# A change to a kernel

A Trainium2 kernel in raw Bass. Each change is traced through the code before it is run; then its result is given, and at the end why.

## The inputs

From the reference program:

~~~python
kernel_name = 'mk_sandwich_d2_jaxref_r8_40e147'
~~~

The reference program's inputs, by name, type and shape:

~~~text
L0_attn_x: float32 [2, 1024, 128]
L0_attn_w: float32 [128]
L0_attn_u: float32 [128]
L0_attn_rk: float32 [128]
L0_attn_rv: float32 [128]
L0_attn_rr: float32 [128]
L0_attn_crk: float32 [128]
L0_attn_crr: float32 [128]
L0_attn_Wk: float32 [128, 128]
L0_attn_Wv: float32 [128, 128]
L0_attn_Wr: float32 [128, 128]
L0_attn_Wck: float32 [512, 128]
L0_attn_Wcv: float32 [128, 512]
L0_attn_Wcr: float32 [128, 128]
L0_attn_ln1_g: float32 [128]
L0_attn_ln1_b: float32 [128]
L0_attn_ln2_g: float32 [128]
L0_attn_ln2_b: float32 [128]
L0_ffn_wf: float32 [128, 128]
L0_ffn_uf: float32 [128, 128]
L0_ffn_bf: float32 [128]
L0_ffn_wi: float32 [128, 128]
L0_ffn_ui: float32 [128, 128]
L0_ffn_bi: float32 [128]
L0_ffn_wc: float32 [128, 128]
L0_ffn_uc: float32 [128, 128]
L0_ffn_bc: float32 [128]
L0_ffn_wo: float32 [128, 128]
L0_ffn_uo: float32 [128, 128]
L0_ffn_bo: float32 [128]
L0_ffn_in_c: float32 [128]
L1_attn_Wq: float32 [128, 128]
L1_attn_bq: float32 [128]
L1_attn_Wk: float32 [128, 128]
L1_attn_bk: float32 [128]
L1_attn_Wv: float32 [128, 128]
L1_attn_bv: float32 [128]
L1_attn_Wo: float32 [128, 128]
L1_attn_bo: float32 [128]
L1_ffn_w_router: float32 [8, 128]
L1_ffn_w_gate: float32 [8, 352, 128]
L1_ffn_w_up: float32 [8, 352, 128]
L1_ffn_w_down: float32 [8, 128, 352]
~~~

## The kernel

This version passes the check below. Parts that the changes do not touch are left out, as marked.

~~~python
from contextlib import ExitStack
import concourse.bass as bass
from concourse import mybir
ALU = mybir.AluOpType
ACT = mybir.ActivationFunctionType
AXX = mybir.AxisListType.X
F32 = mybir.dt.float32
BF16 = mybir.dt.bfloat16
I32 = mybir.dt.int32
U32 = mybir.dt.uint32
B, T, C = 2, 1024, 128
P = 128
NT = B * T // P
TB = T // P
CH = 512
NCH = B * T // CH
QPB = T // CH
TPC = CH // P
H, D = 16, 8
HG = 4
NG = H // HG
E, FI = 8, 352
FIP = 384
NF = FIP // P
LN_EPS = 1e-5
NEG = -1e38
SCALE = float(D) ** -0.5
BLOCKS = ["wk", "wv", "wr", "wcr", "wck0", "wck1", "wck2", "wck3", "wcv0", "wcv1", "wcv2", "wcv3", "ident",
          "wf", "wi", "wc", "uf", "ui", "uc", "wo", "uo", "aq", "aqr", "ak", "akr", "av", "ao", "row0"]
VECS = ["w", "u", "rk", "rv", "rr", "crk", "crr", "g1", "b1", "g2", "b2", "bf", "bi", "bc", "in_c",
        "bq", "bqr", "bk", "bkr"] + [f"n{k}" for k in range(8)]
ROWS = ["bo", "bv", "bao"]
Q_PART = (0, 0, 0, 1, 1, 2)
K_PART = (0, 1, 2, 0, 1, 0)
NP6 = len(Q_PART)
STK = D * NP6
NPT = 8
GROUPS = B * NG
UNITS = TB * HG
MROW = 96
def sandwich_kernel(nc, x_in, wt_in, vec_in, rows_in, cos_in, sin_in, wg_in, wu_in, wd_in, wrt_in, out):
    ctx = ExitStack()
    with ctx:
        def sb(name, shape, dt=F32):
            return ctx.enter_context(nc.sbuf_tensor(name, shape, dt))
        sems = {}
        def S(name):
            if name not in sems:
                sems[name] = ctx.enter_context(nc.semaphore(name))
            return sems[name]
        X = sb("X", [P, NT, C])
        XN = sb("XN", [P, NT, C])
        TM = sb("TM", [P, NT, C])
        CT = sb("CT", [P, B * T])
        XS = sb("XS", [P, B, T + 1])
        WT = sb("WT", [P, len(BLOCKS) * P])
        VEC = sb("VEC", [P, len(VECS)])
        ROW = sb("ROW", [P, len(ROWS) * P])
        OMV = sb("OMV", [P, 8])
        WMA = sb("WMA", [P, 8 * P])
        WMB = sb("WMB", [P, 8 * P])
        COS = sb("COS", [P, T])
        SIN = sb("SIN", [P, T])
        WG = sb("WG", [P, E, FI])
        WU = sb("WU", [P, E, FI])
        WD = sb("WD", [P, E, NF, C])
        WRT = sb("WRT", [P, E])
        ST = sb("ST", [P, NT, 6])
        MV = sb("MV", [P, NT, 2])
        RS = sb("RS", [P, NT])
        RS2 = sb("RS2", [P, NT])
        NV = sb("NV", [P, NT])
        NI = sb("NI", [P, NT], I32)
        ND = sb("ND", [P, NT])
        GB0 = sb("GB0", [P, 4])
        ARENA = sb("ARENA", [P, 96 * 256])
        ps01 = [ctx.enter_context(nc.psum_tensor(f"bank{i}", [P, CH], F32)) for i in range(2)]
        PSP = [ctx.enter_context(nc.psum_tensor(f"banks{2 + 2 * i}", [P, 2 * CH], F32)) for i in range(2)]
        ps67 = [ctx.enter_context(nc.psum_tensor(f"bank{6 + i}", [P, CH], F32)) for i in range(2)]
        PS = [p[:, :] for p in PSP]
        bank = [ps01[0][:, :], ps01[1][:, :], PSP[0][:, 0:CH], PSP[0][:, CH:], PSP[1][:, 0:CH], PSP[1][:, CH:],
                ps67[0][:, :], ps67[1][:, :]]
        def blk(name):
            k = BLOCKS.index(name)
            return WT[:, k * P:(k + 1) * P]
        def vec(name):
            k = VECS.index(name)
            return VEC[:, k:k + 1]
        def row(name):
            k = ROWS.index(name)
            return ROW[:, k * P:(k + 1) * P]
        ident = blk("ident")
        def arena(kib, n, dt=F32):
            v = ARENA[:, kib * 256:kib * 256 + n]
            return v
        Kc = [arena(0 + 4 * b, T) for b in range(B)]
        Vc = [arena(8 + 4 * b, T) for b in range(B)]
        SR = [arena(16 + 4 * b, T) for b in range(B)]
        DD = [arena(24 + 4 * b, T) for b in range(B)]
        EA = [arena(32 + 4 * b, T) for b in range(B)]
        EB = [arena(40 + 4 * b, T) for b in range(B)]
        MM = [arena(48 + 5 * b, T + 1) for b in range(B)]
        SS = [arena(58 + 5 * b, T + 1) for b in range(B)]
        AA = [arena(68 + 5 * b, T + 1) for b in range(B)]
        SG = [arena(78 + 4 * b, T) for b in range(B)]
        RL = [arena(86 + 2 * k, CH) for k in range(4)]
        KC = [arena(2 * k, CH) for k in range(8)]
        SCR = [arena(24 + 2 * k, CH) for k in range(2)]
        OUT1 = arena(32, B * T).rearrange("p (i c) -> p i c", c=C)
        FG = [arena(0 + 2 * k, CH) for k in range(4)]
        IGT = [arena(8 + 2 * k, CH) for k in range(4)]
        GG = [arena(16 + 2 * k, CH) for k in range(4)]
        CST = [arena(24 + 4 * k, T) for k in range(2)]
        HH = arena(40, B * T).rearrange("p (i c) -> p i c", c=C)
        VS = ARENA[:, 0:32 * 256].rearrange("p (i h e) -> p i h e", h=H, e=32)
        PT = [arena(32 + 4 * k, T) for k in range(NPT)]
        RT1 = [arena(48 + 2 * k, CH) for k in range(2)]
        RT2 = [arena(52 + 2 * k, CH) for k in range(2)]
        PARTS = [ARENA[:, (56 + 3 * k) * 256:(59 + 3 * k) * 256].bitcast(BF16).rearrange("p (s t) -> p s t", s=3)
                 for k in range(2)]
        QS = ARENA[:, 64 * 256:80 * 256].bitcast(BF16).rearrange("p (s h t) -> p s h t", s=2, h=HG)
        KS = ARENA[:, 80 * 256:96 * 256].bitcast(BF16).rearrange("p (s h t) -> p s h t", s=2, h=HG)
        OT = XN
        OE = XS[:, :, :].rearrange("p b t -> p (b t)")[:, 0:T]
        IDB = sb("IDB", [P, P], BF16)
        MX = sb("MX", [P, HG * TB, QPB])
        MQ = sb("MQ", [P, HG * TB])
        MR = sb("MR", [P, HG * TB])
        M3 = sb("M3", [P, 3, HG * TB], BF16)
        M3T = sb("M3T", [3 * HG * TB, P], BF16)
        RDEN = sb("RDEN", [P, QPB, TPC, HG])
        QD = nc.dram_tensor("q_stacks", (P, NP6, B * T), BF16, kind="Internal").ap()
        KD = nc.dram_tensor("k_stacks", (P, NP6, B * T), BF16, kind="Internal").ap()
        SL = [arena(0 + 2 * k, FI) for k in range(2)]
        HB = [arena(4 + 2 * k, FIP) for k in range(2)]
        HT = [arena(8 + 2 * k, FIP) for k in range(2)]
        YO = arena(12, B * T).rearrange("p (i c) -> p i c", c=C)
        LG = sb("LG", [P, NT, E])
        TOP = sb("TOP", [P, NT, 8])
        TIX = sb("TIX", [P, NT, 8], U32)
        TIF = sb("TIF", [P, NT, 2])
        W12 = sb("W12", [P, NT, 2])
        CMB = sb("CMB", [P, NT, E])
        CM2 = sb("CM2", [P, NT, E])
        def side_work(g):
            at = [[] for _ in range(UNITS)]
            if g + 1 < GROUPS:
                todo = [("scores", g + 1, j, qt, kk) for j in range(HG) for qt in range(TB) for kk in range(QPB)]
                last = 26
                for k, op in enumerate(todo):
                    at[k * last // len(todo)].append(op)
                at[29].append(("maxima", g + 1))
            if g >= 1:
                at[9].append(("output", g - 1, 0))
                at[10].append(("output", g - 1, 1))
            return at
        FIRST_SIDE = [("scores", 0, j, qt, kk) for j in range(HG) for qt in range(TB) for kk in range(QPB)]
        FIRST_SIDE += [("maxima", 0)]
        LAST_SIDE = [("output", GROUPS - 1, 0), ("output", GROUPS - 1, 1)]
# ... lines 160 to 163 left out
            def __init__(self, eng, name):
                self.eng, self.sem, self.n = eng, S(name), 0
            def __call__(self, ins):
                ins.then_inc(self.sem, 1)
                self.n += 1
            def sync(self):
                self.eng.wait_ge(self.sem, self.n)
        @block.sync
        def _(sp):
            xv = x_in.rearrange("b (i p) c -> b p i c", p=P)
            n0 = BLOCKS.index("wf") * P
            sp.dma_start(X[:, 0:TB, :], xv[0]).then_inc(S("x_loaded0"), 16)
            sp.dma_start(VEC[:, :], vec_in).then_inc(S("vec_loaded"), 16)
            sp.dma_start(WT[:, 0:n0], wt_in[:, 0:n0]).then_inc(S("w1_loaded"), 16)
            sp.dma_start(X[:, TB:NT, :], xv[1]).then_inc(S("x_loaded1"), 16)
            sp.dma_start(WT[:, n0:], wt_in[:, n0:]).then_inc(S("w2_loaded"), 16)
            sp.dma_start(ROW[:, :], rows_in).then_inc(S("w2_loaded"), 16)
            sp.dma_start(COS[:, :], cos_in).then_inc(S("rope_loaded"), 16)
            sp.dma_start(SIN[:, :], sin_in).then_inc(S("rope_loaded"), 16)
            sp.dma_start(WG[:, :, :], wg_in).then_inc(S("moe_loaded"), 16)
            sp.dma_start(WU[:, :, :], wu_in).then_inc(S("moe_loaded"), 16)
            sp.dma_start(WD[:, :, :, :], wd_in).then_inc(S("moe_loaded"), 16)
            sp.dma_start(WRT[:, :], wrt_in).then_inc(S("moe_loaded"), 16)
            for n in range(2 * NCH):
                c, side = n // 2, n % 2
                sp.wait_ge(S("parts_ready"), n + 1)
                ts = slice(c * CH, (c + 1) * CH)
                src, dst = PARTS[n % 2], (QD, KD)[side]
                at = 0
                for k in (3, 2, 1):
                    if side == 0:
                        s1 = src[:, 3 - k:4 - k, :].to_broadcast([P, k, CH])
                    else:
                        s1 = src[:, 0:k, :]
                    sp.dma_start(dst[:, at:at + k, ts], s1).then_inc(S(f"parts_stored{n % 2}"), 16)
                    at += k
            def load_stacks(g):
                b, h0, slot = g // NG, g % NG * HG, g % 2
                ts = slice(b * T, (b + 1) * T)
                for dst, src in ((QS, QD), (KS, KD)):
                    v = src.rearrange("(h d) s t -> h (d s) t", d=D)[h0:h0 + HG, :, ts].rearrange("h r t -> r h t")
                    sp.dma_start(dst[0:STK, slot, :, :], v).then_inc(S(f"stacks_loaded{slot}"), 16)
            def place_maxima(g):
                sp.wait_ge(S("side_used"), side_at[("maxima", g)] + 1)
                for k in range(3):
                    dst = QS[MROW + k:MROW + k + 1, g % 2, :, :].rearrange("p h (t q) -> p (h t) q", q=P)
                    sp.dma_start(dst, M3T[k * HG * TB:(k + 1) * HG * TB, :]).then_inc(S("maxima_placed"), 16)
            sp.wait_ge(S("stacks_cleared"), 1)
            for k in range(2):
                sp.wait_ge(S(f"parts_stored{k}"), 48 * NCH)
            load_stacks(0)
            load_stacks(1)
            place_maxima(0)
            for g in range(GROUPS):
                if g + 1 < GROUPS:
                    place_maxima(g + 1)
                if g + 2 < GROUPS:
                    sp.wait_ge(S("scores_filled"), UNITS * (g + 1))
                    load_stacks(g + 2)
            ov = out.rearrange("b (i p) c -> b p i c", p=P)
            for b in range(B):
                sp.wait_ge(S(f"x_done{b}"), 1)
                sp.dma_start(ov[b], X[:, b * TB:(b + 1) * TB, :]).then_inc(S("out_stored"), 16)
            sp.wait_ge(S("out_stored"), 32)
        @block.gpsimd
        def _(pool):
            st = Steps(pool, "pool_steps")
            st(pool.memset(XS[:, :, 0:1], 0.0))
            for b in range(B):
                st(pool.memset(MM[b][:, 0:1], NEG))
                st(pool.memset(SS[b][:, 0:1], 1.0))
                last = pool.memset(AA[b][:, 0:1], 0.0)
                if b == B - 1:
                    last.then_inc(S("scan_starts_set"), 1)
                else:
                    st(last)
            pool.wait_ge(S("vec_loaded"), 16)
            pool.wait_ge(S("w1_loaded"), 16)
            for k, name in enumerate(("rk", "rv", "rr", "crr", "crk")):
                st(pool.tensor_scalar(OMV[:, k:k + 1], vec(name), -1.0, 1.0, ALU.mult, ALU.add))
            st.sync()
            for k, name in enumerate(("rk", "rv", "rr", "crr")):
                pool.tensor_scalar(WMA[:, k * P:(k + 1) * P], WT[:, k * P:(k + 1) * P], vec(name), None, ALU.mult)
                pool.tensor_scalar(WMB[:, k * P:(k + 1) * P], WT[:, k * P:(k + 1) * P], OMV[:, k:k + 1], None,
                                   ALU.mult).then_inc(S("mix_scaled"), 1)
            pool.tensor_scalar(WMA[:, 4 * P:8 * P], WT[:, 4 * P:8 * P], vec("crk"), None, ALU.mult)
            pool.tensor_scalar(WMB[:, 4 * P:8 * P], WT[:, 4 * P:8 * P], OMV[:, 4:5], None,
                               ALU.mult).then_inc(S("mix_scaled"), 1)
            pool.wait_ge(S("w1_loaded"), 16)
            pool.tensor_copy(IDB[:, :], ident).then_inc(S("ident_bf16"), 1)
            pool.wait_ge(S("kc_ready"), 4 * NCH)
            st(pool.memset(ARENA[:, 64 * 256:96 * 256], 0.0))
            st.sync()
            pool.memset(KS[MROW:MROW + 3, :, :, :], 1.0).then_inc(S("stacks_cleared"), 1)
            pool.wait_ge(S("stacks_cleared"), 1)
            pool.wait_ge(S("h_filled"), NCH)
            st(pool.memset(ARENA[:, 0:32 * 256], 0.0))
            st.sync()
            pool.memset(VS[:, :, :, D:D + 1], 1.0).then_inc(S("v_cleared"), 1)
        @block.vector
        def _(dve):
            st = Steps(dve, "dve_steps")
            def stats(tiles, src):
                for i in tiles:
                    st(dve.bn_stats(ST[:, i, :], src(i)))
                st.sync()
                for i in tiles:
                    st(dve.bn_aggr(MV[:, i, :], ST[:, i, :]))
                st.sync()
            def rsqrt(dst, var, tiles):
                lo, hi = tiles[0], tiles[-1] + 1
                v, g, d, y = NV[:, lo:hi], NI[:, lo:hi], ND[:, lo:hi], dst[:, lo:hi]
# ... lines 276 to 288 left out
            def var_of(tiles):
                return MV[:, tiles[0]:tiles[-1] + 1, 1]
            def scaled(tiles, dst, src, r, sem=None):
                for i in tiles:
                    ins = dve.tensor_scalar(dst(i), src(i), MV[:, i, 0:1], r[:, i:i + 1], ALU.subtract, ALU.mult)
                    if sem and i == tiles[-1]:
                        ins.then_inc(S(sem), 1)
                    else:
                        st(ins)
            def tm(i):
                return TM[:, i, :]
            def xt(i):
                return X[:, i, :]
            def add_ln(b, src, nxt):
                tiles = range(b * TB, (b + 1) * TB)
                stats(tiles, src)
                rsqrt(RS, var_of(tiles), tiles)
                scaled(tiles, tm, src, RS)
                st.sync()
                ins = dve.tensor_tensor(X[:, tiles[0]:tiles[-1] + 1, :], X[:, tiles[0]:tiles[-1] + 1, :],
                                        TM[:, tiles[0]:tiles[-1] + 1, :], ALU.add)
                if nxt is None:
                    ins.then_inc(S(f"x_done{b}"), 1)
                    return
                st(ins)
                st.sync()
                stats(tiles, xt)
                rsqrt(RS, var_of(tiles), tiles)
                scaled(tiles, tm, xt, RS, nxt)
# ... lines 318 to 381 left out
            def mix_out(c):
                dve.wait_ge(S("cr_sigmoid"), c + 1)
                dve.wait_ge(S("vc_ready"), c + 1)
                o = OUT1[:, c * TPC:(c + 1) * TPC, :]
                dve.tensor_tensor(o, SCR[c % 2].rearrange("p (i c) -> p i c", c=C),
                                  bank[4 + c % 2][:, :].rearrange("p (i c) -> p i c", c=C), ALU.mult)\
                   .then_inc(S("vc_used"), 1)
                dve.wait_ge(S("vc_used"), c + 1)
                st(dve.tensor_tensor(o, o, XN[:, c * TPC:(c + 1) * TPC, :], ALU.add))
# ... lines 391 to 443 left out
            def side(op):
# ... lines 445 to 468 left out
                else:
# ... lines 470 to 476 left out
                    dve.tensor_tensor(dst, v[:, :, :, 0:D], RDEN[:, half, :, :].unsqueeze(3).to_broadcast([P, TPC, HG, D]),
                                      ALU.mult).then_inc(S("side_used"), 1)
            for op in FIRST_SIDE:
                side(op)
# ... lines 481 to 489 left out
            for b in range(B):
# ... lines 491 to 500 left out
                st(dve.tensor_copy(TIF[:, ts, :], TIX[:, ts, 0:2]))
                dve.tensor_tensor(W12[:, ts, 1], TOP[:, ts, 1], TOP[:, ts, 0], ALU.subtract)\
                   .then_inc(S("logit_gap"), 1)
                dve.wait_ge(S("gap_exp"), b + 1)
                st(dve.tensor_scalar(W12[:, ts, 0], W12[:, ts, 1], 1.0, None, ALU.add))
                st.sync()
                st(dve.reciprocal(W12[:, ts, 0], W12[:, ts, 0]))
                st.sync()
                st(dve.tensor_tensor(W12[:, ts, 1], W12[:, ts, 1], W12[:, ts, 0], ALU.mult))
                n0 = VECS.index("n0")
                for k, dst in ((0, CMB), (1, CM2)):
                    num = VEC[:, n0:n0 + E].unsqueeze(1).to_broadcast([P, TB, E])
                    st(dve.tensor_tensor(dst[:, ts, :], num, TIF[:, ts, k:k + 1].to_broadcast([P, TB, E]),
                                         ALU.is_equal))
                    st.sync()
                    st(dve.tensor_tensor(dst[:, ts, :], dst[:, ts, :],
                                         W12[:, ts, k:k + 1].to_broadcast([P, TB, E]), ALU.mult))
                st.sync()
                st(dve.tensor_tensor(CMB[:, ts, :], CMB[:, ts, :], CM2[:, ts, :], ALU.add))
            st.sync()
            for k in range(2):
                st(dve.memset(HB[k][:, FI:FIP], 0.0))
            for s in range(NT * E + 2):
                if s < NT * E:
                    i, e = s // E, s % E
                    dve.wait_ge(S("silu_done"), s + 1)
                    dve.wait_ge(S("up_filled"), s + 1)
                    if s >= 2:
                        dve.wait_ge(S("h_turned"), s - 1)
                    dve.scalar_tensor_tensor(out=HB[s % 2][:, 0:FI], in0=SL[s % 2], scalar=CMB[:, i, e:e + 1],
                                             in1=bank[2 + s % 2][:, 0:FI], op0=ALU.mult, op1=ALU.mult)\
                       .then_inc(S("hidden_ready"), 1)
                if s >= E + 1 and (s - 1) % E == 0:
                    i = (s - 1) // E - 1
                    dve.wait_ge(S("down_done"), E * (i + 1))
                    dve.tensor_copy(YO[:, i, :], bank[6 + i % 2][:, 0:P]).then_inc(S("tile_copied"), 1)
                    if (i + 1) % TB == 0:
                        dve.wait_ge(S("tile_copied"), i + 1)
                        add_ln(i // TB, lambda i: YO[:, i, :], None)
        @block.scalar
        def _(act):
            for c in range(NCH):
# ... lines 543 to 546 left out
                act.activation(XS[:, b, 1 + q * CH:1 + (q + 1) * CH], bank[c][:, :], ACT.Identity,
                               bias=vec("b1"), scale=vec("g1")).then_inc(S("xa_evacuated"), 1)
            for n in range(12):
                b, kind, q = n // 6, n % 6 // 2, n % 2
# ... lines 551 to 554 left out
            for b in range(B):
                act.wait_ge(S(f"d_ready{b}"), 1)
                act.activation(EA[b], EA[b], ACT.Exp)
                act.activation(EB[b], EB[b], ACT.Exp, scale=-1.0).then_inc(S(f"ab_exp{b}"), 1)
            for b in range(B):
                act.wait_ge(S(f"s_ready{b}"), 1)
# ... lines 561 to 625 left out
            for u in range(GROUPS * UNITS + 1):
                g = u // UNITS
                if u < GROUPS * UNITS:
# ... lines 629 to 631 left out
                    for q in range(1):
                        act.activation(PT[u % NPT], PS[u % 2], ACT.Exp, scale=SCALE).then_inc(S("exp_done"), 1)
                if (u % UNITS == 4 and g >= 1) or u == GROUPS * UNITS:
                    act.wait_ge(S("av_steps"), TB * g)
# ... lines 636 to 640 left out
            for c in range(NCH):
                act.wait_ge(S("o_transposed"), c + 1)
                act.activation(CT[:, c * CH:(c + 1) * CH], bank[c][:, :], ACT.Identity).then_inc(S("ot_evacuated"), 1)
            for c in range(NCH):
                act.wait_ge(S("m_transposed"), c + 1)
                act.activation(CT[:, c * CH:(c + 1) * CH], bank[c][:, :], ACT.Identity).then_inc(S("m_evacuated"), 1)
            for b in range(B):
                act.wait_ge(S("logit_gap"), b + 1)
                ts = slice(b * TB, (b + 1) * TB)
                act.activation(W12[:, ts, 1], W12[:, ts, 1], ACT.Exp).then_inc(S("gap_exp"), 1)
            for s in range(NT * E + 1):
                if s < NT * E:
                    act.wait_ge(S("gate_filled"), s + 1)
                    if s >= 2:
                        act.wait_ge(S("hidden_ready"), s - 1)
                    act.activation(SL[s % 2], bank[s % 2][:, 0:FI], ACT.Silu).then_inc(S("silu_done"), 1)
                if s >= 1:
                    act.wait_ge(S("h_turned"), s)
                    if s >= 3:
                        act.wait_ge(S("down_done"), s - 2)
                    act.activation(HT[(s - 1) % 2], bank[4 + (s - 1) % 2][:, 0:FIP], ACT.Identity)\
                       .then_inc(S("ht_ready"), 1)
        @block.tensor
        def _(pe):
            def transposes(src, c, dst, sem):
                for j in range(TPC):
                    ins = pe.transpose(dst[:, j * P:(j + 1) * P], src(c * TPC + j), ident)
                ins.then_inc(S(sem), 1)
            def tm(i):
                return TM[:, i, :]
            pe.wait_ge(S("w1_loaded"), 16)
            n = 0
            for b in range(B):
# ... lines 674 to 676 left out
                for kind in range(3):
                    pe.wait_ge(S("mix_scaled"), kind + 1)
                    for q in range(QPB):
                        pe.wait_ge(S("xa_evacuated"), QPB * b + q + 1)
# ... lines 681 to 723 left out
            def kc_out(c):
                pe.wait_ge(S("kc_ready"), 4 * c + 4)
                if c >= 2:
                    pe.wait_ge(S("vc_used"), c - 1)
                for i in range(TPC):
                    for j in range(4):
                        ins = pe.matmul(bank[4 + c % 2][:, i * P:(i + 1) * P], KC[(4 * c + j) % 8][:, i * P:(i + 1) * P],
                                        blk(f"wcv{j}"), start=j == 0, stop=j == 3)
                ins.then_inc(S("vc_ready"), 1)
# ... lines 733 to 773 left out
            def qk_in(c):
                pe.wait_ge(S("a_evacuated"), c + 1)
                for k, name in enumerate(("aq", "aqr", "ak", "akr")):
                    m = 4 * c + k
                    if m >= 8:
                        pe.wait_ge(S("qk_used"), m - 7)
                    pe.matmul(bank[m % 8][:, :], blk(name), CT[:, c * CH:(c + 1) * CH], start=True, stop=True)\
                      .then_inc(S("qk_filled"), 1)
# ... lines 782 to 823 left out
            def scores(u):
                g, kt, j = u // UNITS, u % UNITS // HG, u % HG
                if u % UNITS == 0:
                    pe.wait_ge(S("maxima_placed"), 48 * (g + 1))
                if u >= 2:
                    pe.wait_ge(S("exp_done"), u - 1)
                for q in range(QPB):
                    ins = pe.matmul(PS[u % 2][:, q * CH:(q + 1) * CH], KS[:, g % 2, j, kt * P:(kt + 1) * P],
                                    QS[:, g % 2, j, q * CH:(q + 1) * CH], start=True, stop=True)
                ins.then_inc(S("scores_filled"), 1)
            def weigh(k):
                g, kt = k // TB, k % TB
                pe.wait_ge(S("exp_done"), HG * (k + 1))
                if kt == 0 and g >= 1:
                    pe.wait_ge(S("o_evacuated"), QPB * g)
                for q in range(QPB):
                    for j in range(HG):
                        ins = pe.matmul(bank[6 + q][32 * j:32 * (j + 1), :],
                                        VS[:, g // NG * TB + kt, g % NG * HG + j, :],
                                        PT[(HG * k + j) % NPT][:, q * CH:(q + 1) * CH],
                                        start=kt == 0, stop=kt == TB - 1)
                ins.then_inc(S("av_steps"), 1)
# ... lines 846 to 857 left out
            for op in LAST_SIDE:
                side(op)
            pe.wait_ge(S("side_used"), len(every))
            pe.wait_ge(S("exp_done"), GROUPS * UNITS)
            for c in range(NCH):
# ... lines 863 to 871 left out
            for b in range(B):
                pe.wait_ge(S(f"m_in_ready{b}"), 1)
                for q in range(QPB):
                    transposes(tm, QPB * b + q, bank[QPB * b + q], "m_transposed")
# ... lines 876 to 881 left out
            pe.wait_ge(S("logit_gap"), B)
            for s in range(NT * E + 2):
                if s < NT * E:
                    i, e = s // E, s % E
                    if s >= 2:
                        pe.wait_ge(S("silu_done"), s - 1)
                    pe.matmul(bank[s % 2][:, 0:FI], CT[:, i * P:(i + 1) * P], WG[:, e, :], start=True, stop=True)\
                      .then_inc(S("gate_filled"), 1)
                    if s >= 2:
                        pe.wait_ge(S("hidden_ready"), s - 1)
                    pe.matmul(bank[2 + s % 2][:, 0:FI], CT[:, i * P:(i + 1) * P], WU[:, e, :], start=True, stop=True)\
                      .then_inc(S("up_filled"), 1)
                if 1 <= s <= NT * E:
                    k = s - 1
                    pe.wait_ge(S("hidden_ready"), k + 1)
                    if k >= 2:
                        pe.wait_ge(S("ht_ready"), k - 1)
                    for j in range(NF):
                        ins = pe.transpose(bank[4 + k % 2][:, j * P:(j + 1) * P], HB[k % 2][:, j * P:(j + 1) * P],
                                           ident)
                    ins.then_inc(S("h_turned"), 1)
                if s >= 2:
                    k = s - 2
                    i, e = k // E, k % E
                    pe.wait_ge(S("ht_ready"), k + 1)
                    if e == 0 and i >= 2:
                        pe.wait_ge(S("tile_copied"), i - 1)
                    for j in range(NF):
                        ins = pe.matmul(bank[6 + i % 2][:, 0:P], HT[k % 2][:, j * P:(j + 1) * P], WD[:, e, j, :],
                                        start=e == 0 and j == 0, stop=e == E - 1 and j == NF - 1)
                    ins.then_inc(S("down_done"), 1)
_N_OUT = (B, T, C)
def _laid_out(f):
    import numpy as np
    f = {k: np.asarray(v, np.float32) for k, v in f.items()}
    a, l, n = "L0_attn_", "L0_ffn_", "L1_attn_"
    turn = (np.arange(C) // D) * D + (np.arange(C) % D + D // 2) % D
    w = {"wk": f[a + "Wk"].T, "wv": f[a + "Wv"].T, "wr": f[a + "Wr"].T, "wcr": f[a + "Wcr"].T,
         "wf": f[l + "wf"].T, "wi": f[l + "wi"].T, "wc": f[l + "wc"].T, "uf": f[l + "uf"].T, "ui": f[l + "ui"].T,
         "uc": f[l + "uc"].T, "wo": f[l + "wo"].T, "uo": f[l + "uo"].T, "aq": f[n + "Wq"].T, "aqr": f[n + "Wq"][turn].T,
         "ak": f[n + "Wk"].T, "akr": f[n + "Wk"][turn].T, "av": f[n + "Wv"].T, "ao": f[n + "Wo"].T,
         "ident": np.eye(C, dtype=np.float32)}
    for j in range(4):
        w[f"wck{j}"] = f[a + "Wck"].T[:, j * C:(j + 1) * C]
        w[f"wcv{j}"] = f[a + "Wcv"].T[j * C:(j + 1) * C]
    w["row0"] = np.zeros((C, C), np.float32)
    w["row0"][0] = 1.0
    v = {"w": f[a + "w"], "u": f[a + "u"], "rk": f[a + "rk"], "rv": f[a + "rv"], "rr": f[a + "rr"],
         "crk": f[a + "crk"], "crr": f[a + "crr"], "g1": f[a + "ln1_g"], "b1": f[a + "ln1_b"], "g2": f[a + "ln2_g"],
         "b2": f[a + "ln2_b"], "bf": f[l + "bf"], "bi": f[l + "bi"], "bc": f[l + "bc"], "in_c": f[l + "in_c"],
         "bq": f[n + "bq"], "bqr": f[n + "bq"][turn], "bk": f[n + "bk"], "bkr": f[n + "bk"][turn]}
    v.update({f"n{k}": np.full(C, k, np.float32) for k in range(8)})
    rows = np.zeros((C, len(ROWS) * C), np.float32)
    for k, b in enumerate((f[l + "bo"], f[n + "bv"], f[n + "bo"])):
        rows[0, k * C:(k + 1) * C] = b
    inv = (1.0 / 10000.0 ** (np.arange(0, D, 2, dtype=np.float32) / np.float32(D))).astype(np.float32)
    ang = np.arange(T, dtype=np.float32)[:, None] * inv[None, :]
    ang = np.concatenate([ang, ang], 1).T
    sign = np.where(np.arange(D) < D // 2, -1.0, 1.0).astype(np.float32)[:, None]
    wd = np.zeros((C, E, NF, C), np.float32)
    down = f["L1_ffn_w_down"]
    for j in range(NF):
        part = down[:, :, j * C:(j + 1) * C]
        wd[:part.shape[2], :, j, :] = part.transpose(2, 0, 1)
    return {
        "x": f["L0_attn_x"],
        "wt": np.concatenate([w[k] for k in BLOCKS], 1),
        "vec": np.stack([v[k] for k in VECS], 1),
        "rows": rows,
        "cos": np.tile(np.cos(ang).astype(np.float32), (H, 1)),
        "sin": np.tile((np.sin(ang) * sign).astype(np.float32), (H, 1)),
        "wg": f["L1_ffn_w_gate"].transpose(2, 0, 1),
        "wu": f["L1_ffn_w_up"].transpose(2, 0, 1),
        "wd": wd,
        "wrt": f["L1_ffn_w_router"].T,
    }
def kernel(**inputs):
# ... lines 959 to 963 left out
    for name, a in _laid_out(inputs).items():
        a = np.ascontiguousarray(a)
        arrays[f"in_{name}"] = a
        args.append(nc.dram_tensor(f"in_{name}", a.shape, mybir.dt.from_np(a.dtype), kind="ExternalInput").ap())
    args.append(nc.dram_tensor("out_x", _N_OUT, F32, kind="ExternalOutput").ap())
# ... lines 969 to 972 left out
~~~

## The check

Each version is built for the chip and then run in the instruction-level simulator with its race detector on. The run must end, and the outputs must be finite and agree with the reference within bounds. A version can fail by a data race, a semaphore race, a deadlock, NaN or inf, wrong values, a read of memory that it has not written, or a refusal by the build. The simulator fills memory that was never written with NaN and refuses most reads of bytes that still belong to an earlier tile.

## Change 1, to the kernel above

~~~diff
--- before.py
+++ after.py
@@ -26,9 +26,10 @@
 NEG = -1e38
 SCALE = float(D) ** -0.5
 BLOCKS = ["wk", "wv", "wr", "wcr", "wck0", "wck1", "wck2", "wck3", "wcv0", "wcv1", "wcv2", "wcv3", "ident",
-          "wf", "wi", "wc", "uf", "ui", "uc", "wo", "uo", "aq", "aqr", "ak", "akr", "av", "ao", "row0"]
+          "wf", "wi", "wc", "uf", "ui", "uc", "wo", "uo", "aq", "aqr", "ak", "akr", "av", "ao", "row0",
+          "ones", "tri", "iota", "slots"]
 VECS = ["w", "u", "rk", "rv", "rr", "crk", "crr", "g1", "b1", "g2", "b2", "bf", "bi", "bc", "in_c",
-        "bq", "bqr", "bk", "bkr"] + [f"n{k}" for k in range(8)]
+        "bq", "bqr", "bk", "bkr"]
 ROWS = ["bo", "bv", "bao"]
 Q_PART = (0, 0, 0, 1, 1, 2)
 K_PART = (0, 1, 2, 0, 1, 0)
@@ -37,6 +38,10 @@
 NPT = 8
 GROUPS = B * NG
 UNITS = TB * HG
+NPAIR = 2 * B * T
+NS = (NPAIR + E * (P - 1)) // P
+NSP = 40
+NX = 4
 MROW = 96
 def sandwich_kernel(nc, x_in, wt_in, vec_in, rows_in, cos_in, sin_in, wg_in, wu_in, wd_in, wrt_in, out):
     ctx = ExitStack()
@@ -134,14 +139,37 @@
         SL = [arena(0 + 2 * k, FI) for k in range(2)]
         HB = [arena(4 + 2 * k, FIP) for k in range(2)]
         HT = [arena(8 + 2 * k, FIP) for k in range(2)]
-        YO = arena(12, B * T).rearrange("p (i c) -> p i c", c=C)
-        LG = sb("LG", [P, NT, E])
-        TOP = sb("TOP", [P, NT, 8])
-        TIX = sb("TIX", [P, NT, 8], U32)
-        TIF = sb("TIF", [P, NT, 2])
-        W12 = sb("W12", [P, NT, 2])
-        CMB = sb("CMB", [P, NT, E])
-        CM2 = sb("CM2", [P, NT, E])
+        XG = [ARENA[:, (12 * 256 + k * P):(12 * 256 + (k + 1) * P)] for k in range(NX)]
+        YG = [ARENA[:, (16 * 256 + k * P):(16 * 256 + (k + 1) * P)] for k in range(NX)]
+        XC = [ARENA[:, (14 * 256 + k * P):(14 * 256 + (k + 1) * P)] for k in range(2)]
+        LOH = arena(20, 2 * NT * P).rearrange("p (n q) -> p n q", q=P)
+        HOH = arena(46, 2 * NT * NSP).rearrange("p (n t) -> p n t", t=NSP)
+        HVAL = arena(36, 2 * NT * 2 * NSP).rearrange("p (n t) -> p n t", t=2 * NSP)
+        YK = [arena(52 + 8 * k, B * T // 2 * 2).rearrange("p (i c) -> p i c", c=C) for k in range(2)]
+        LG = arena(84, NT * E).rearrange("p (i e) -> p i e", e=E)
+        TOP = arena(85, NT * 8).rearrange("p (i e) -> p i e", e=8)
+        TIX = arena(86, NT * 8).bitcast(U32).rearrange("p (i e) -> p i e", e=8)
+        TIF = sb("TIF", [P, 2, NT])
+        W12 = sb("W12", [P, 2, NT])
+        CHO = arena(72, 2 * NT * E).rearrange("p (k i e) -> p k i e", i=NT, e=E)
+        CHS = arena(73, NT * E).rearrange("p (i e) -> p i e", e=E)
+        TOT = arena(74, NT * E).rearrange("p (e i) -> p e i", i=NT)
+        CUM = arena(75, NT * E).rearrange("p (e i) -> p e i", i=NT)
+        BASE = arena(76, NT * E).rearrange("p (i e) -> p i e", e=E)
+        PPOS = arena(77, 2 * NT * E).rearrange("p (n e) -> p n e", e=E)
+        EXC = arena(78, NSP * E).rearrange("p (t e) -> p t e", e=E)
+        NE, TE, TEC, OFF = (ARENA[:, 80 * 256 + k * E:80 * 256 + (k + 1) * E] for k in range(4))
+        NEI = ARENA[:, 80 * 256 + 4 * E:80 * 256 + 5 * E].bitcast(I32)
+        small = [ARENA[:, 81 * 256 + k * NSP:81 * 256 + (k + 1) * NSP] for k in range(12)]
+        POS, LOF, HIF = (v[:, 0:2 * NT] for v in small[0:3])
+        POSI, LOI, HII = (v[:, 0:2 * NT].bitcast(I32) for v in small[3:6])
+        PAIR, EMPTY, SLOTW = small[6:9]
+        EXT = small[9]
+        GIX = sb("GIX", [P, NSP], U32)
+        SIX = sb("SIX", [P, NSP], U32)
+        EXI = sb("EXI", [P, NSP], I32)
+        XD = nc.dram_tensor("moe_in", (B * T, C), F32, kind="Internal").ap()
+        YD = nc.dram_tensor("moe_out", (NPAIR + NSP * P, C), F32, kind="Internal").ap()
         def side_work(g):
             at = [[] for _ in range(UNITS)]
             if g + 1 < GROUPS:
@@ -220,6 +248,17 @@
                 if g + 2 < GROUPS:
                     sp.wait_ge(S("scores_filled"), UNITS * (g + 1))
                     load_stacks(g + 2)
+            xd = XD.rearrange("(i p) c -> p i c", p=P)
+            for b in range(B):
+                sp.wait_ge(S(f"m_in_ready{b}"), 1)
+                sp.dma_start(xd[:, b * TB:(b + 1) * TB, :], TM[:, b * TB:(b + 1) * TB, :]).then_inc(S("m_stored"), 16)
+            for k in range(NX):
+                sp.wait_ge(S(f"written{k}"), 16 * len(range(k, NS, NX)))
+            yd = YD[0:NPAIR, :].rearrange("(k i p) c -> k p i c", k=2, p=P)
+            for b in range(B):
+                ts = slice(b * TB, (b + 1) * TB)
+                for k in range(2):
+                    sp.dma_start(YK[k][:, ts, :], yd[k][:, ts, :]).then_inc(S(f"y_loaded{b}"), 16)
             ov = out.rearrange("b (i p) c -> b p i c", p=P)
             for b in range(B):
                 sp.wait_ge(S(f"x_done{b}"), 1)
@@ -260,6 +299,19 @@
             st(pool.memset(ARENA[:, 0:32 * 256], 0.0))
             st.sync()
             pool.memset(VS[:, :, :, D:D + 1], 1.0).then_inc(S("v_cleared"), 1)
+            pool.wait_ge(S("m_stored"), 32)
+            pool.wait_ge(S("slots_ready"), 1)
+            for s in range(NS + NX - 1):
+                if s < NS:
+                    if s >= NX:
+                        pool.wait_ge(S("x_turned"), s - NX + 1)
+                    pool.indirect_dma_start(XG[s % NX], None, XD, bass.IndirectOffsetOnAxis(GIX[:, s:s + 1], 0))\
+                        .then_inc(S(f"gathered{s % NX}"), 16)
+                if s >= NX - 1:
+                    t = s - NX + 1
+                    pool.wait_ge(S("tile_scaled"), t + 1)
+                    pool.indirect_dma_start(YD, bass.IndirectOffsetOnAxis(SIX[:, t:t + 1], 0), YG[t % NX], None)\
+                        .then_inc(S(f"written{t % NX}"), 16)
         @block.vector
         def _(dve):
             st = Steps(dve, "dve_steps")
@@ -498,45 +550,118 @@
                 for i in range(b * TB, (b + 1) * TB):
                     st(dve.max_index(TIX[:, i, :], TOP[:, i, :], LG[:, i, :]))
                 st.sync()
-                st(dve.tensor_copy(TIF[:, ts, :], TIX[:, ts, 0:2]))
-                dve.tensor_tensor(W12[:, ts, 1], TOP[:, ts, 1], TOP[:, ts, 0], ALU.subtract)\
+                st(dve.tensor_copy(TIF[:, :, ts], TIX[:, ts, 0:2].rearrange("p i k -> p k i")))
+                dve.tensor_tensor(W12[:, 1, ts], TOP[:, ts, 1], TOP[:, ts, 0], ALU.subtract)\
                    .then_inc(S("logit_gap"), 1)
+                st.sync()
+                for k in range(2):
+                    st(dve.tensor_tensor(CHO[:, k, ts, :], blk("iota")[:, 0:E].unsqueeze(1).to_broadcast([P, TB, E]),
+                                         TIF[:, k, ts].unsqueeze(2).to_broadcast([P, TB, E]), ALU.is_equal))
+                st.sync()
+                dve.tensor_tensor(CHS[:, ts, :], CHO[:, 0, ts, :], CHO[:, 1, ts, :], ALU.add)\
+                   .then_inc(S("choices_ready"), 1)
+            dve.wait_ge(S("counts_filled"), 1)
+            st(dve.tensor_copy(TOT, bank[3][:, 0:NT * E].rearrange("p (i e) -> p e i", e=E)))
+            for b in range(B):
+                ts = slice(b * TB, (b + 1) * TB)
                 dve.wait_ge(S("gap_exp"), b + 1)
-                st(dve.tensor_scalar(W12[:, ts, 0], W12[:, ts, 1], 1.0, None, ALU.add))
-                st.sync()
-                st(dve.reciprocal(W12[:, ts, 0], W12[:, ts, 0]))
-                st.sync()
-                st(dve.tensor_tensor(W12[:, ts, 1], W12[:, ts, 1], W12[:, ts, 0], ALU.mult))
-                n0 = VECS.index("n0")
-                for k, dst in ((0, CMB), (1, CM2)):
-                    num = VEC[:, n0:n0 + E].unsqueeze(1).to_broadcast([P, TB, E])
-                    st(dve.tensor_tensor(dst[:, ts, :], num, TIF[:, ts, k:k + 1].to_broadcast([P, TB, E]),
-                                         ALU.is_equal))
+                st(dve.tensor_scalar(W12[:, 0, ts], W12[:, 1, ts], 1.0, None, ALU.add))
+            st.sync()
+            st(dve.tensor_tensor_scan(CUM.rearrange("p e i -> p (e i)"), blk("ones"), TOT.rearrange("p e i -> p (e i)"),
+                                      0.0, ALU.mult, ALU.add))
+            st(dve.tensor_reduce(NE, TOT, AXX, ALU.add))
+            st.sync()
+            st(dve.tensor_scalar(NEI, NE, float(P - 1), None, ALU.add))
+            st(dve.tensor_tensor(CUM, CUM, TOT, ALU.subtract))
+            st.sync()
+            st(dve.tensor_scalar(NEI, NEI, P.bit_length() - 1, None, ALU.logical_shift_right))
+            st(dve.reciprocal(W12[:, 0, :], W12[:, 0, :]))
+            st.sync()
+            st(dve.tensor_copy(TE, NEI))
+            st(dve.tensor_tensor(W12[:, 1, :], W12[:, 1, :], W12[:, 0, :], ALU.mult))
+            st.sync()
+            st(dve.tensor_tensor_scan(TEC, blk("ones")[:, 0:E], TE, 0.0, ALU.mult, ALU.add))
+            st.sync()
+            st(dve.tensor_tensor(OFF, TEC, TE, ALU.subtract))
+            st.sync()
+            st(dve.scalar_tensor_tensor(out=OFF, in0=OFF, scalar=float(P), in1=CUM[:, :, 0], op0=ALU.mult,
+                                        op1=ALU.subtract))
+            st.sync()
+            st(dve.tensor_tensor(CUM, CUM, OFF.unsqueeze(2).to_broadcast([P, E, NT]), ALU.add))
+            st(dve.tensor_tensor(EXC, blk("iota")[:, 0:NSP].unsqueeze(2).to_broadcast([P, NSP, E]),
+                                 TEC.unsqueeze(1).to_broadcast([P, NSP, E]), ALU.is_ge))
+            st.sync()
+            st(dve.tensor_tensor(BASE, CUM.rearrange("p e i -> p i e"),
+                                 bank[2][:, 0:NT * E].rearrange("p (i e) -> p i e", e=E), ALU.add))
+            st(dve.tensor_reduce(EXT, EXC, AXX, ALU.add))
+            st.sync()
+            st(dve.tensor_tensor(PPOS.rearrange("p (k i) e -> p k i e", k=2), CHO,
+                                 BASE.unsqueeze(1).to_broadcast([P, 2, NT, E]), ALU.mult))
+            st(dve.tensor_scalar(EXI[:, :], EXT, float(E - 1), None, ALU.min))
+            st.sync()
+            st(dve.tensor_reduce(POS, PPOS, AXX, ALU.add))
+            st.sync()
+            st(dve.tensor_copy(POSI, POS))
+            st.sync()
+            st(dve.tensor_scalar(LOI, POSI, P - 1, None, ALU.bitwise_and))
+            st(dve.tensor_scalar(HII, POSI, P.bit_length() - 1, None, ALU.logical_shift_right))
+            st.sync()
+            st(dve.tensor_copy(HIF, HII))
+            st(dve.tensor_copy(LOF, LOI))
+            st.sync()
+            st(dve.tensor_tensor(HOH, blk("iota")[:, 0:NSP].unsqueeze(1).to_broadcast([P, 2 * NT, NSP]),
+                                 HIF.unsqueeze(2).to_broadcast([P, 2 * NT, NSP]), ALU.is_equal))
+            st.sync()
+            st(dve.tensor_tensor(HVAL[:, :, 0:NSP], HOH,
+                                 blk("slots")[:, NSP:NSP + 2 * NT].unsqueeze(2).to_broadcast([P, 2 * NT, NSP]),
+                                 ALU.mult))
+            st(dve.tensor_tensor(HVAL[:, :, NSP:], HOH,
+                                 W12[:, :, :].rearrange("p k i -> p (k i)").unsqueeze(2).to_broadcast([P, 2 * NT, NSP]),
+                                 ALU.mult))
+            for k in range(4):
+                ns = slice(k * NT // 2, (k + 1) * NT // 2)
+                if k == 0:
                     st.sync()
-                    st(dve.tensor_tensor(dst[:, ts, :], dst[:, ts, :],
-                                         W12[:, ts, k:k + 1].to_broadcast([P, TB, E]), ALU.mult))
-                st.sync()
-                st(dve.tensor_tensor(CMB[:, ts, :], CMB[:, ts, :], CM2[:, ts, :], ALU.add))
-            st.sync()
+                dve.tensor_tensor(LOH[:, ns, :], blk("iota").unsqueeze(1).to_broadcast([P, NT // 2, P]),
+                                  LOF[:, ns].unsqueeze(2).to_broadcast([P, NT // 2, P]), ALU.is_equal)\
+                   .then_inc(S("onehots_ready"), 1)
             for k in range(2):
                 st(dve.memset(HB[k][:, FI:FIP], 0.0))
-            for s in range(NT * E + 2):
-                if s < NT * E:
-                    i, e = s // E, s % E
-                    dve.wait_ge(S("silu_done"), s + 1)
-                    dve.wait_ge(S("up_filled"), s + 1)
+            dve.wait_ge(S("table_filled"), 1)
+            st(dve.tensor_copy(PAIR, bank[4][:, 0:NSP]))
+            st(dve.tensor_copy(SLOTW, bank[4][:, NSP:2 * NSP]))
+            st.sync()
+            st(dve.tensor_scalar(EMPTY, PAIR, 0.0, None, ALU.is_equal))
+            st.sync()
+            st(dve.tensor_tensor(EXT, EMPTY, PAIR, ALU.add))
+            st(dve.tensor_tensor(EMPTY, EMPTY, blk("slots")[:, 0:NSP], ALU.mult))
+            st.sync()
+            st(dve.tensor_scalar(GIX[:, :].bitcast(I32), EXT, -1.0, None, ALU.add))
+            st(dve.scalar_tensor_tensor(out=SIX[:, :].bitcast(I32), in0=PAIR, scalar=-1.0, in1=EMPTY, op0=ALU.add,
+                                        op1=ALU.add))
+            st.sync()
+            dve.tensor_scalar(GIX[:, :].bitcast(I32), GIX[:, :].bitcast(I32), B * T - 1, None, ALU.bitwise_and)\
+               .then_inc(S("slots_ready"), 1)
+            for s in range(NS + 1):
+                if s < NS:
+                    dve.wait_ge(S("x_turned"), s + 1)
                     if s >= 2:
-                        dve.wait_ge(S("h_turned"), s - 1)
-                    dve.scalar_tensor_tensor(out=HB[s % 2][:, 0:FI], in0=SL[s % 2], scalar=CMB[:, i, e:e + 1],
-                                             in1=bank[2 + s % 2][:, 0:FI], op0=ALU.mult, op1=ALU.mult)\
+                        dve.wait_ge(S("up_filled"), s - 1)
+                    dve.tensor_copy(XC[s % 2], bank[7][:, s % 2 * P:(s % 2 + 1) * P]).then_inc(S("xc_ready"), 1)
+                if s >= 1:
+                    t = s - 1
+                    dve.wait_ge(S("silu_done"), t + 1)
+                    dve.wait_ge(S("up_filled"), t + 1)
+                    if t >= 2:
+                        dve.wait_ge(S("h_turned"), t - 1)
+                    dve.tensor_tensor(HB[t % 2][:, 0:FI], SL[t % 2], bank[2 + t % 2][:, 0:FI], ALU.mult)\
                        .then_inc(S("hidden_ready"), 1)
-                if s >= E + 1 and (s - 1) % E == 0:
-                    i = (s - 1) // E - 1
-                    dve.wait_ge(S("down_done"), E * (i + 1))
-                    dve.tensor_copy(YO[:, i, :], bank[6 + i % 2][:, 0:P]).then_inc(S("tile_copied"), 1)
-                    if (i + 1) % TB == 0:
-                        dve.wait_ge(S("tile_copied"), i + 1)
-                        add_ln(i // TB, lambda i: YO[:, i, :], None)
+            for b in range(B):
+                ts = slice(b * TB, (b + 1) * TB)
+                dve.wait_ge(S(f"y_loaded{b}"), 32)
+                st(dve.tensor_tensor(YK[0][:, ts, :], YK[0][:, ts, :], YK[1][:, ts, :], ALU.add))
+                st.sync()
+                add_ln(b, lambda i: YK[0][:, i, :], None)
         @block.scalar
         def _(act):
             for c in range(NCH):
@@ -647,19 +772,26 @@
             for b in range(B):
                 act.wait_ge(S("logit_gap"), b + 1)
                 ts = slice(b * TB, (b + 1) * TB)
-                act.activation(W12[:, ts, 1], W12[:, ts, 1], ACT.Exp).then_inc(S("gap_exp"), 1)
-            for s in range(NT * E + 1):
-                if s < NT * E:
+                act.activation(W12[:, 1, ts], W12[:, 1, ts], ACT.Exp).then_inc(S("gap_exp"), 1)
+            for s in range(NS + 2):
+                if s < NS:
                     act.wait_ge(S("gate_filled"), s + 1)
                     if s >= 2:
                         act.wait_ge(S("hidden_ready"), s - 1)
                     act.activation(SL[s % 2], bank[s % 2][:, 0:FI], ACT.Silu).then_inc(S("silu_done"), 1)
-                if s >= 1:
-                    act.wait_ge(S("h_turned"), s)
-                    if s >= 3:
-                        act.wait_ge(S("down_done"), s - 2)
-                    act.activation(HT[(s - 1) % 2], bank[4 + (s - 1) % 2][:, 0:FIP], ACT.Identity)\
-                       .then_inc(S("ht_ready"), 1)
+                if 1 <= s <= NS:
+                    t = s - 1
+                    act.wait_ge(S("h_turned"), t + 1)
+                    if t >= 2:
+                        act.wait_ge(S("down_done"), t - 1)
+                    act.activation(HT[t % 2], bank[4 + t % 2][:, 0:FIP], ACT.Identity).then_inc(S("ht_ready"), 1)
+                if s >= 2:
+                    t = s - 2
+                    act.wait_ge(S("down_done"), t + 1)
+                    if t >= NX:
+                        act.wait_ge(S(f"written{t % NX}"), 16 * (t // NX))
+                    act.activation(YG[t % NX], bank[6][:, t % 2 * P:(t % 2 + 1) * P], ACT.Identity,
+                                   scale=SLOTW[:, t:t + 1]).then_inc(S("tile_scaled"), 1)
         @block.tensor
         def _(pe):
             def transposes(src, c, dst, sem):
@@ -879,37 +1011,55 @@
                     ins = pe.matmul(bank[b][:, (i % TB) * E:(i % TB + 1) * E], CT[:, i * P:(i + 1) * P], WRT[:, :],
                                     start=True, stop=True)
                 ins.then_inc(S("router_filled"), 1)
-            pe.wait_ge(S("logit_gap"), B)
-            for s in range(NT * E + 2):
-                if s < NT * E:
-                    i, e = s // E, s % E
+            pe.wait_ge(S("choices_ready"), B)
+            chosen = CHS.rearrange("p i e -> p (i e)")
+            pe.matmul(bank[2][:, 0:NT * E], blk("tri"), chosen, start=True, stop=True)
+            pe.matmul(bank[3][:, 0:NT * E], blk("ones"), chosen, start=True, stop=True).then_inc(S("counts_filled"), 1)
+            for n in range(2 * NT):
+                if n % (NT // 2) == 0:
+                    pe.wait_ge(S("onehots_ready"), n // (NT // 2) + 1)
+                ins = pe.matmul(bank[4][:, 0:2 * NSP], LOH[:, n, :], HVAL[:, n, :], start=n == 0, stop=n == 2 * NT - 1)
+            ins.then_inc(S("table_filled"), 1)
+            def turn_x(t):
+                pe.wait_ge(S(f"gathered{t % NX}"), 16 * (t // NX + 1))
+                if t >= 2:
+                    pe.wait_ge(S("xc_ready"), t - 1)
+                pe.transpose(bank[7][:, t % 2 * P:(t % 2 + 1) * P], XG[t % NX], ident).then_inc(S("x_turned"), 1)
+            turn_x(0)
+            for s in range(NS + 2):
+                if s < NS:
+                    e = pe.value_load(EXI[0:1, s:s + 1], min_val=0, max_val=E - 1)
+                    pe.wait_ge(S("xc_ready"), s + 1)
                     if s >= 2:
                         pe.wait_ge(S("silu_done"), s - 1)
-                    pe.matmul(bank[s % 2][:, 0:FI], CT[:, i * P:(i + 1) * P], WG[:, e, :], start=True, stop=True)\
-                      .then_inc(S("gate_filled"), 1)
+                    pe.matmul(bank[s % 2][:, 0:FI], XC[s % 2], WG[:, :, :].rearrange("p e f -> p (e f)")[:, bass.ds(e * FI, FI)],
+                              start=True, stop=True).then_inc(S("gate_filled"), 1)
                     if s >= 2:
                         pe.wait_ge(S("hidden_ready"), s - 1)
-                    pe.matmul(bank[2 + s % 2][:, 0:FI], CT[:, i * P:(i + 1) * P], WU[:, e, :], start=True, stop=True)\
-                      .then_inc(S("up_filled"), 1)
-                if 1 <= s <= NT * E:
-                    k = s - 1
-                    pe.wait_ge(S("hidden_ready"), k + 1)
-                    if k >= 2:
-                        pe.wait_ge(S("ht_ready"), k - 1)
+                    pe.matmul(bank[2 + s % 2][:, 0:FI], XC[s % 2], WU[:, :, :].rearrange("p e f -> p (e f)")[:, bass.ds(e * FI, FI)],
+                              start=True, stop=True).then_inc(S("up_filled"), 1)
+                    if s + 1 < NS:
+                        turn_x(s + 1)
+                if s >= 2:
+                    t = s - 2
+                    e = pe.value_load(EXI[0:1, t:t + 1], min_val=0, max_val=E - 1)
+                    pe.wait_ge(S("ht_ready"), t + 1)
+                    if t >= 2:
+                        pe.wait_ge(S("tile_scaled"), t - 1)
                     for j in range(NF):
-                        ins = pe.transpose(bank[4 + k % 2][:, j * P:(j + 1) * P], HB[k % 2][:, j * P:(j + 1) * P],
+                        ins = pe.matmul(bank[6][:, t % 2 * P:(t % 2 + 1) * P], HT[t % 2][:, j * P:(j + 1) * P],
+                                        WD[:, :, :, :].rearrange("p e j c -> p (e j c)")[:, bass.ds(e * (NF * C) + j * C, C)],
+                                        start=j == 0, stop=j == NF - 1)
+                    ins.then_inc(S("down_done"), 1)
+                if 1 <= s <= NS:
+                    t = s - 1
+                    pe.wait_ge(S("hidden_ready"), t + 1)
+                    if t >= 2:
+                        pe.wait_ge(S("ht_ready"), t - 1)
+                    for j in range(NF):
+                        ins = pe.transpose(bank[4 + t % 2][:, j * P:(j + 1) * P], HB[t % 2][:, j * P:(j + 1) * P],
                                            ident)
                     ins.then_inc(S("h_turned"), 1)
-                if s >= 2:
-                    k = s - 2
-                    i, e = k // E, k % E
-                    pe.wait_ge(S("ht_ready"), k + 1)
-                    if e == 0 and i >= 2:
-                        pe.wait_ge(S("tile_copied"), i - 1)
-                    for j in range(NF):
-                        ins = pe.matmul(bank[6 + i % 2][:, 0:P], HT[k % 2][:, j * P:(j + 1) * P], WD[:, e, j, :],
-                                        start=e == 0 and j == 0, stop=e == E - 1 and j == NF - 1)
-                    ins.then_inc(S("down_done"), 1)
 _N_OUT = (B, T, C)
 def _laid_out(f):
     import numpy as np
@@ -926,11 +1076,17 @@
         w[f"wcv{j}"] = f[a + "Wcv"].T[j * C:(j + 1) * C]
     w["row0"] = np.zeros((C, C), np.float32)
     w["row0"][0] = 1.0
+    w["ones"] = np.ones((C, C), np.float32)
+    w["tri"] = np.triu(np.ones((C, C), np.float32), 1)
+    w["iota"] = np.tile(np.arange(C, dtype=np.float32), (C, 1))
+    part, pair = np.arange(P)[:, None], np.arange(2 * NT)[None]
+    w["slots"] = np.zeros((C, C), np.float32)
+    w["slots"][:, 0:NSP] = 1 + NPAIR + np.arange(NSP)[None] * P + part
+    w["slots"][:, NSP:NSP + 2 * NT] = 1 + pair * P + part
     v = {"w": f[a + "w"], "u": f[a + "u"], "rk": f[a + "rk"], "rv": f[a + "rv"], "rr": f[a + "rr"],
          "crk": f[a + "crk"], "crr": f[a + "crr"], "g1": f[a + "ln1_g"], "b1": f[a + "ln1_b"], "g2": f[a + "ln2_g"],
          "b2": f[a + "ln2_b"], "bf": f[l + "bf"], "bi": f[l + "bi"], "bc": f[l + "bc"], "in_c": f[l + "in_c"],
          "bq": f[n + "bq"], "bqr": f[n + "bq"][turn], "bk": f[n + "bk"], "bkr": f[n + "bk"][turn]}
-    v.update({f"n{k}": np.full(C, k, np.float32) for k in range(8)})
     rows = np.zeros((C, len(ROWS) * C), np.float32)
     for k, b in enumerate((f[l + "bo"], f[n + "bv"], f[n + "bo"])):
         rows[0, k * C:(k + 1) * C] = b
~~~

### Trace

1. The hunks in order.
- BLOCKS gains "ones", "tri", "iota", "slots" (WT widens by 4·128 columns); VECS loses n0..n7.
- Constants: NPAIR = 4096, NS = (4096 + 8·127)//128 = 39, NSP = 40, NX = 4.
- ARENA views XG, YG, XC, LOH, HOH, HVAL, YK, LG, TOP, TIX, CHO to EXT; SBUF tensors GIX, SIX, EXI; DRAM tensors XD, YD.
- SP: stores TM to XD (`m_stored`), waits `written{k}`, loads YK (`y_loaded{b}`).
- Pool: indirect gathers into XG, scatters from YG (`gathered`, `written`).
- DVE: builds the routing table from banks 2, 3, 4; copies halves of bank 7 to XC; forms HB; final add.
- ACT: loop over NS; reads halves of bank 6 into YG.
- PE: count matmuls (banks 2, 3), table matmul (bank 4), `turn_x` into bank 7, `value_load` of EXI, down matmuls into halves of bank 6.
- Host: the four new blocks.

2. ARENA layout in KiB: XG 12–14, XC 14–15, YG 16–18, LOH 20–36 (4096 floats), HVAL 36–46 (2560 floats), HOH 46–51 (1280 floats), YK 52–60 and 60–68, CHO 72–73, PPOS 77–78, EXC 78–79.25, NE..NEI at 80, `small` 81–82.9 (480 floats), LG 84, TOP 85, TIX 86. No two views overlap. WT grows by 2 KiB per partition while several small tensors move into ARENA, so the sum is skipped.

3. Do the new views collide with attention's use of ARENA? KS occupies 80–96 KiB and QS 64–80. PE waits `exp_done >= GROUPS * UNITS` and `side_used` before the router matmuls, and DVE's writes follow `router_filled`. The lines that write LG and TOP are left out, as are parts of `side`; nothing is concluded from them.

4. Routing arithmetic. TOT is the per-tile count from bank 3, waited with `counts_filled`. The `tri` matmul into bank 2 carries no increment; the Trainium skill, "TensorE: Matmul & The Clock Gate", states that matmuls complete in program order, so the increment on the second covers the first. NEI = (NE + 127) >> 7 gives tiles per expert, at most 39 in total. POS lies below 39·128, so HIF ≤ 38 < NSP. Occupied slots give SIX = PAIR − 1 in 0..4095; empty slots give −1 + (1 + NPAIR + t·128 + p), inside YD's 4096 + 5120 rows. Each of rows 0..4095 is scattered once, so the YK load reads written rows. Indices within one scatter are unique.

5. Is HVAL ordered before PE reads it? `st.sync()` at `k == 0` follows both HVAL writes and precedes the first `onehots_ready` increment. EXI is written earlier and synced as well. PE reads EXI after `turn_x(0)`, behind `onehots_ready` = 4 on its own queue. That closes EXI.

6. HB's tail: `st(dve.memset(HB[k][:, FI:FIP], 0.0))` is followed by several `st.sync()` before any `hidden_ready`, and PE's transposes wait on that semaphore.

7. Gathers and `gathered{k}`. Gather s into XG[s % 4] waits `x_turned >= s - 3` for s ≥ 4, meaning `turn_x(s - 4)` has read the slot. So one DMA per semaphore is in flight, and PE's wait 16·(t//4 + 1) matches: t = 0 waits 16, t = 38 waits 160 on `gathered2`. SP's totals are 160, 160, 160, 144 for k = 0..3, equal to the scatters t = 0..38. ACT waits `written{t % 4} >= 16 * (t // 4)` before reusing YG, so that count is also unambiguous.

8. Deadlock? Pool at s = 3 issues gather 3, then waits `tile_scaled >= 1`. That needs `down_done >= 1` at PE s = 2. Before that, PE runs `turn_x(3)`, which needs gather 3, already issued. Pool s = 4 waits `x_turned >= 1`, met. PE s = 3 runs `turn_x(4)` needing gather 4, issued after scatter 0, which needs only PE s = 2 and ACT s = 2. ACT s = 2 needs `h_turned >= 2`, issued at the end of PE s = 2, which needs `hidden_ready >= 2` from DVE s = 2, which first waits `x_turned >= 3` from PE s = 1. No cycle forms; the pattern shifts by one each trip to the last.

9. Bank 7. Its halves are columns 0:128 and 128:256, bytes 0–511 and 512–1023 of one 2 KiB bank, all 128 partitions. PE writes `pe.transpose(bank[7][:, t % 2 * P:...` after `xc_ready >= t - 1`, only for t ≥ 2. DVE reads `dve.tensor_copy(XC[s % 2], bank[7][:, s % 2 * P:...` after `x_turned >= s + 1`. Can the write of one half meet the read of the other? `turn_x(s + 1)` is issued in PE trip s after `pe.wait_ge(S("xc_ready"), s + 1)`, so copy s has completed. Copy s + 1 waits `x_turned >= s + 2`, that very transpose. `turn_x(s + 2)` follows `xc_ready >= s + 2`. PE and DVE alternate strictly; the wait in the PE loop closes bank 7.

10. Bank 6. Before, the down result alternated banks 6 and 7; now both halves sit in bank 6. PE's down for t waits `ht_ready >= t + 1` and `tile_scaled >= t - 1`, which orders it after ACT's read of tile t − 2 only. ACT reads tile t − 1, the other half, at its trip s = t + 1. The ACT order in trip s is Silu s, HT for s − 1, YG for s − 2. Take t = 1. ACT trip 2 writes HT 1 (`ht_ready` = 2), and its next instruction reads `bank[6][:, 0:128]` for tile 0, waiting `down_done >= 1`, already met. PE trip 3 issues down 1 into `bank[6][:, 128:256]` after `ht_ready >= 2`, with no `tile_scaled` wait since t < 2.

11. Does any other PE wait before down 1 cover ACT's YG 0? PE trip 3 waits `xc_ready >= 4`, `silu_done >= 2` (ACT trip 1), `hidden_ready >= 2`, and in `turn_x(4)` `gathered0 >= 32`. Gather 4 is issued by Pool at s = 4, after `pool.wait_ge(S("tile_scaled"), 1)` at s = 3. So down 1 is ordered after YG 0 through Pool. In general down t, in PE trip t + 2, follows `turn_x(t + 3)`; gather t + 3 follows Pool trip t + 2, which waited `tile_scaled >= t`, the read of tile t − 1. The suspicion of step 10 closes for t + 3 < 39.

12. The last trips. `turn_x(s + 1)` runs only while s + 1 < 39, so the last is in trip 37, covering down 35. Down 36 in trip 38 has only `tile_scaled >= 35` directly and `>= 35` through gather 38. ACT's read of tile 35 raises the count to 36. Trip 38 also waits `silu_done >= 37` (ACT trip 36) and `ht_ready >= 37` (ACT trip 37, before YG 35). Nothing orders down 36 into `bank[6][:, 0:128]` against ACT's read of `bank[6][:, 128:256]` for tile 35. Down 37 against YG 36, and down 38 against YG 37, stand likewise. The Trainium skill, "PSUM — Partial Sum Buffer", states that two engines on one bank × quadrant collide even at disjoint columns.

13. New operands. GpSimd touches only SBUF and DRAM. Each DVE instruction has at most one PSUM input. The Trainium skill does not say whether `value_load`, a register-offset matmul operand, or float-to-int32 outputs of `tensor_scalar` are accepted, so a refusal by the build cannot be excluded or shown. `m_stored` and `y_loaded{b}` are waited only at their full 32.

14. Weighing. A build refusal would come first but rests on no printed line. The fault shown is the unordered PE write and ACT read of bank 6 for tiles 36 to 38, absent from every schedule's ordering. The forecast is a PSUM bank conflict reported as a data race, with some chance that the detector compares bytes only or that the build refuses an operand.

Verdict before the run: it fails with a data race (chance of passing: 27 in 100).

### Result

The version failed with a data race.

~~~text
PsumBankConflict: PSUM bank conflict (core 0): PE WRITE(bank6) and the earlier Activation READ(bank6) both use PSUM bank 6, partitions 0-31, and nothing orders them: the earlier instruction is Activation instruction #490 and engine PE is only synchronized with Activation instructions through #489.
Prior Instruction I-4696 : ACT Activation wait:S[written3]>=128 out=[dt.float32@ARENA_set+4480:[[24576, 128], [1, 128]]] in=[dt.float32@bank6_set+128:[[512, 128], [1, 128]], 0, dt.float32@ARENA_set+21091:[[24576, 128], [1, 1]], 0] func=ActivationFunctionType.Identity  update:S[tile_scaled]++1
Current Instruction I-10126 :  PE Matmult out=[dt.float32@bank6_set:[[512, 128], [1, 128]]] in=[dt.float32@WD_set:R[PE_tmp_10124][[3072, 128], [1, 128]], dt.float32@ARENA_set+2048:[[24576, 128], [1, 128]]] start_tensor_calc=True stop_tensor_calc=False tile_size=(128, 128) tile_position=(0, 0) 
~~~

## Trying a fix

Step 12 found this fault: `written3`>=128 marks Activation #490 as tile 35's read at `bank6_set+128`; the PE write at `bank6_set` is down 36. While both halves share bank 6, PE can be made to wait for the preceding tile's scaling, so the existing `tile_scaled` wait is tightened.

~~~diff
--- before.py
+++ after.py
@@ -1045,6 +1045,6 @@
                     e = pe.value_load(EXI[0:1, t:t + 1], min_val=0, max_val=E - 1)
                     pe.wait_ge(S("ht_ready"), t + 1)
-                    if t >= 2:
-                        pe.wait_ge(S("tile_scaled"), t - 1)
+                    if t >= 1:
+                        pe.wait_ge(S("tile_scaled"), t)
                     for j in range(NF):
                         ins = pe.matmul(bank[6][:, t % 2 * P:(t % 2 + 1) * P], HT[t % 2][:, j * P:(j + 1) * P],
~~~

Down t now follows ACT's read of tile t − 1 for every t, including 36 to 38. That read needs `down_done` = t and `h_turned` = t + 1, both issued in the preceding PE trip, so no cycle forms. Gathers already imposed this order earlier. The remaining risk lies after the reported stop: the last scatters, the YK loads and the final sums, whose values have not been checked. Their printed waits look complete, so passing is likely. Chance of passing: 86 in 100.

The patched version passed the check.

The run confirms that the new `tile_scaled` wait closes all three unordered pairs; it was not run on a chip. The patch cures the fault. Downs 1 to 35 already had this order through Pool, so it gives up overlap with the preceding tile's read only in the trips of downs 36 to 38. Another place is ACT: with its `YG` block before its `HT` block, `ht_ready` would cover that read.

## Why change 1 failed

The deciding rule is in the Trainium skill, "PSUM — Partial Sum Buffer": two engines on one bank × quadrant collide even at disjoint columns. Before the change, consecutive token tiles accumulated in different banks, 6 and 7, so the wait for the tile two earlier was enough. On a chip, harm would come where the two accesses overlap (not run): status 1004 and wrong reads.

The trace in hindsight. Step 12 decided it by going through the last trips separately, after step 11 had found the Pool chain that protects the earlier ones.

The runs settle two doubts. Between two engines in PSUM, the detector judges by bank and partitions rather than bytes, against the chance left open in step 14. The build accepted `value_load`, the register-offset operands and the int32 outputs that step 13 left open.

The pairs of downs 37 and 38 follow from the code but are not reported; the patched version orders them with the same line. Step 3's "DVE's writes follow `router_filled`" rested on left-out lines.

To carry over. When a double buffer is packed into two column halves of one PSUM bank on the same partitions, check that accesses by two engines are ordered even where they touch different halves. Run the final trips separately, since an indirect ordering through a prefetch ends when the prefetch stops.
